# A change to a kernel

A Trainium2 kernel in raw Bass. Each change is traced through the code before it is run; then its result is given, and at the end why.

## The inputs

From the reference program:

~~~python
kernel_name = 'mk_macaron_d2_jaxref_r8_732c5c'
~~~

The reference program's inputs, by name, type and shape:

~~~text
L0_attn_hidden_states: float32 [16, 256, 128]
L0_attn_qkv_w: float32 [384, 128]
L0_attn_qkv_b: float32 [384]
L0_attn_r_w1: float32 [32, 128]
L0_attn_r_b1: float32 [32]
L0_attn_r_w2: float32 [16, 32]
L0_attn_r_b2: float32 [16]
L0_ffn_W: float32 [128, 128]
L0_ffn_b: float32 [128]
L0_ffn_V_r: float32 [128, 32]
L0_ffn_C: float32 [128, 32]
L1_attn_Wq: float32 [128, 128]
L1_attn_Wk: float32 [128, 128]
L1_attn_Wv: float32 [128, 128]
L1_attn_Wo: float32 [128, 128]
L1_attn_bo: float32 [128]
L1_attn_Aq: float32 [16, 128]
L1_attn_Bq: float32 [128, 16]
L1_attn_Ak: float32 [16, 128]
L1_attn_Bk: float32 [128, 16]
L1_attn_Av: float32 [16, 128]
L1_attn_Bv: float32 [128, 16]
L1_attn_Ao: float32 [16, 128]
L1_attn_Bo: float32 [128, 16]
L1_ffn_Wr: float32 [128, 32]
L1_ffn_br: float32 [32]
L1_ffn_Wg_s: float32 [128, 64]
L1_ffn_bg_s: float32 [64]
L1_ffn_Wu_s: float32 [128, 64]
L1_ffn_bu_s: float32 [64]
L1_ffn_Wd_s: float32 [64, 128]
L1_ffn_bd_s: float32 [128]
L1_ffn_Wg: float32 [32, 128, 64]
L1_ffn_bg: float32 [32, 64]
L1_ffn_Wu: float32 [32, 128, 64]
L1_ffn_bu: float32 [32, 64]
L1_ffn_Wd: float32 [32, 64, 128]
L1_ffn_bd: float32 [32, 128]
~~~

## The kernel

This version passes the check below. Parts that the changes do not touch are left out, as marked.

~~~python
import concourse.bass as bass
from concourse import mybir
from contextlib import ExitStack
F32 = mybir.dt.float32
F16 = mybir.dt.float16
ALU = mybir.AluOpType
ACT = mybir.ActivationFunctionType
AX = mybir.AxisListType
P = 128
BATCH, SEQ, DIM = 16, 256, 128
TILES = BATCH * SEQ // P
TPB = SEQ // P
HEADS, HD = 16, 8
LANES = 4
GROUPS = HEADS // LANES
# ... lines 16 to 18 left out
EXPERTS, TOPK, INTER = 32, 8, 64
PAIRS = EXPERTS // 2
# ... lines 21 to 24 left out
WS = 32.0
ROW_MASK, ROW_MAX = 24, 25
UNITS = PAIRS + 1
TPS = 4
WIDE = TPS * P
SUPERS = TILES // TPS
RING = 4
LAG = 3
LO_ROW = 32
B_FFN, B_V, B_O = range(3)
HALF_LAG = 4
def wait(eng, sem, n):
    if isinstance(n, int) and n <= 0:
        return
    eng.wait_ge(sem, n)
def program(nc, io):
    ctx = ExitStack()
    with ctx:
        def sb(name, shape, dt=F32):
            return ctx.enter_context(nc.sbuf_tensor(name, shape, dt))
        def sem(name):
            return ctx.enter_context(nc.semaphore(name))
# ... lines 47 to 54 left out
        ident = sb("ident", [P, P])
        ones16 = sb("ones16", [P, P], F16)
        biases = sb("biases", [P, 3, DIM], F16)
        PS = ctx.enter_context(nc.psum_tensor("PS", [P, 8, 512], F32))
# ... lines 59 to 79 left out
        lora_raw = sb("lora_raw", [P, 4, DIM])
# ... lines 81 to 87 left out
        stacks = sb("stacks", [P, 4 * GROUPS * SEQ], F16)
        qs, ks = (stacks[:, i * 2 * GROUPS * SEQ:(i + 1) * 2 * GROUPS * SEQ].rearrange(
            "p (b v q) -> p b v q", b=2, v=GROUPS) for i in range(2))
        k_lanes_flat = w_wide[:, 1, :, :].bitcast(F16)[:, 0:8, :].rearrange("p a b -> p (a b)")
        k_lanes = k_lanes_flat.rearrange("p (b v j q) -> p b v j q", b=2, v=GROUPS, j=LANES)
        drop_row = sb("drop_row", [P, 2, SEQ], F16)
        mz = sb("mz", [P, TPB, GROUPS, P], F16)
# ... lines 95 to 98 left out
        att = sb("att", [P, 2, TPB, DIM])
        attT = sb("attT", [P, SEQ])
        wg_hi = sb("wg_hi", [P, UNITS, P], F16)
        wg_lo = sb("wg_lo", [P, UNITS, P], F16)
        wu_hi = sb("wu_hi", [P, UNITS, P], F16)
        wu_lo = sb("wu_lo", [P, UNITS, P], F16)
        wd_hi = sb("wd_hi", [P, UNITS, P], F16)
        wd_lo = sb("wd_lo", [P, UNITS, P], F16)
        wr_raw = sb("wr_raw", [P, EXPERTS])
# ... lines 108 to 114 stand in the diff
        logits = sb("logits", [P, TPS, EXPERTS])
        ranked = sb("ranked", [P, TPS, EXPERTS])
# ... lines 117 to 131 stand in the diff
        s_load = sem("s_load")
        s_rload = sem("s_rload")
        s_eps = sem("s_eps")
        s_late = sem("s_late")
        s_x = [sem(f"s_x{i}") for i in range(3)]
        s_out = sem("s_out")
        s_vzero = sem("s_vzero")
# ... lines 139 to 148 left out
        s_scaled = sem("s_scaled")
# ... lines 150 to 194 left out
        s_split = sem("s_split")
        s_split_lo = sem("s_split_lo")
        s_wl = sem("s_wl")
# ... lines 198 to 203 left out
        s_th = sem("s_th")
        s_aff = sem("s_aff")
        s_rank = sem("s_rank")
        s_wv = sem("s_wv")
        s_ws = sem("s_ws")
# ... lines 209 to 214 stand in the diff
        s_u = sem("s_u")
        s_silu = sem("s_silu")
        s_gw = sem("s_gw")
# ... lines 218 to 223 stand in the diff
        s_dT_ps = sem("s_dT_ps")
        s_mup = sem("s_mup")
        def stats(dve, tile0, n, done=s_stat):
            dve.drain()
            for t in range(n):
# ... lines 229 to 233 left out
            nc.vector.tensor_copy(moments[:, bass.ds(tile0, n), :], bnmv[:, 0:n, :]).then_inc(done, 1)
        def rstds(pool, tile0, n, g, par, counts=(s_stat, s_veps, s_rstd)):
            moments_known, eps_added, done = counts
            pool.wait_ge(moments_known, g + 1)
            nc.gpsimd.tensor_tensor(var_eps[:, par, 0:n], moments[:, bass.ds(tile0, n), 1], epsilon[:, 0:n],
                                    ALU.add).then_inc(eps_added, 1)
            pool.wait_ge(eps_added, g + 1)
            nc.gpsimd.tensor_tensor(rstd[:, bass.ds(tile0, n)], var_eps[:, par, 0:n],
                                    minus_half[:, 0:n], ALU.pow).then_inc(done, 1)
        def zero_lanes(engine):
            engine.memset(w_wide[:, 1, 0:PAIRS // 2, :], 0.0).then_inc(s_km0, 1)
# ... lines 245 to 253 left out
        def apply_ln(dve, b, par, g):
            wait(dve, s_xnT_ps, g - 1)
# ... lines 256 to 265 left out
        def apply_wide(engine, ops, n, par, before):
            wait(engine, s_xps, before + n - 1)
# ... lines 268 to 272 left out
        X_BANK = 6
        def wide_transposes(pe, n, par, before):
            g = before + n
            pe.wait_ge(s_xap, g + 1)
            wait(pe, s_wT, g)
# ... lines 278 to 280 left out
        def wide_high(act, n, par, before):
            act.wait_ge(s_xps, before + n + 1)
            nc.scalar.copy(x_hi[:, par, :], PS[:, X_BANK, :]).then_inc(s_xhi, 1)
        def wide_low(dve, n, par, before):
            dve.wait_ge(s_xhi, before + n + 1)
            nc.vector.tensor_tensor(x_lo[:, par, :], PS[:, X_BANK, :], x_hi[:, par, :],
                                    ALU.subtract).then_inc(s_xlo, 1)
        def first_rows(dve, ln0, st, wide_done=0):
            dve.wait_ge(s_rstd, st)
            wait(dve, s_xps, wide_done)
# ... lines 291 to 298 left out
        def ffn0():
            g0, st0, ln0 = BATCH, n_st[0], n_ln[0]
            def transpose_step(pe, b, par):
                g = ln0 + b
                pe.wait_ge(s_xn, g + 1)
                wait(pe, s_xT, g - 1)
# ... lines 305 to 307 left out
            def product_step(pe, b, par):
                g = ln0 + b
                pe.wait_ge(s_xT, g + 1)
                wait(pe, s_xup, g0 + b - 1)
# ... lines 312 to 316 left out
            def update_step(dve, b, par):
                dve.wait_ge(s_ffn, g0 + b + 1)
                x2 = X[:, bass.ds(b * TPB, TPB), :]
                nc.vector.scalar_tensor_tensor(x2, PS[:, 2 + par, 0:SEQ].rearrange("p (t h) -> p t h", t=TPB),
                                               0.5, x2, ALU.mult, ALU.add).then_inc(s_xup, 1)
                stats(dve, b * TPB, TPB)
            def copy_step(act, b, par):
                g = ln0 + b
                act.wait_ge(s_xnT_ps, g + 1)
                wait(act, s_ffn, g0 + b - 1)
                nc.scalar.copy(xT[:, par, :], PS[:, par, 0:SEQ]).then_inc(s_xT, 1)
            with nc.Block() as block:
                @block.vector
                def _(dve):
# ... lines 331 to 339 left out
                def _(pe):
# ... lines 341 to 353 left out
                def _(act):
# ... lines 355 to 361 left out
                def _(pool):
# ... lines 363 to 367 left out
        def front():
# ... lines 369 to 374 left out
            with nc.Block() as block:
                @block.sync
                def _(sp):
                    cuts = (0, 2 * TPB, 8 * TPB, TILES)
                    def x_piece(i):
                        sp.dma_start(X[:, cuts[i]:cuts[i + 1], :], x_dram[:, cuts[i]:cuts[i + 1], :]).then_inc(s_x[i], 16)
                    x_piece(0)
                    for dst, src in early:
                        sp.dma_start(dst[:], src).then_inc(s_load, 16)
                    sp.wait_ge(s_bias, 1)
                    for row in (0, LO_ROW):
                        sp.dma_start(bias_raw[row:row + 1], io["biases"]).then_inc(s_bias_in, 16)
                    x_piece(1), x_piece(2)
                    sp.wait_ge(s_const, 1)
                    for dst, src in router_table:
                        sp.dma_start(dst[:], src).then_inc(s_rload, 16)
                    for dst, src in late:
# ... lines 392 to 398 stand in the diff
                    sp.dma_start(dropped_dram.rearrange("(h p) k -> p h k", p=P),
                                 dropped[:, :, :]).then_inc(s_drop_out, 16)
                    sp.wait_ge(s_drop_out, 16)
                @block.gpsimd
                def _(pool):
                    nc.gpsimd.memset(minus_half[:], -0.5).then_inc(s_eps, 1)
                    nc.gpsimd.memset(epsilon[:], EPS).then_inc(s_eps, 1)
                    for s in (s_att0, s_aT_ps, s_dT, s_dT_ps, s_proj):
# ... lines 407 to 418 left out
                    for t in range(BATCH, BATCH + 3):
                        pool_step(t, t % 2, False, True)
                    zero_lanes(nc.gpsimd)
                    nc.gpsimd.memset(drop_row[:], 0.0).then_inc(s_drop_zero, 1)
                    nc.gpsimd.memset(vp[:], 0.0).then_inc(s_vzero, 1)
# ... lines 424 to 430 stand in the diff
                    nc.gpsimd.tensor_tensor(wr[:, 1, :], wr_raw[:], wr[:, 0, :], ALU.subtract).then_inc(s_split_lo, 1)
                    for i, (hi, lo, w) in enumerate(zip(his, los, raws)):
                        pool.wait_ge(s_split, 2 + i)
                        nc.gpsimd.tensor_tensor(lo[:], w, hi[:], ALU.subtract).then_inc(s_split_lo, 1)
                @block.vector
                def _(dve):
                    nc.vector.memset(bias_raw, 0.0).then_inc(s_bias, 1)
                    nc.vector.memset(r_w2pad[:], 0.0).then_inc(s_const, 1)
                    nc.vector.memset(ones16[:], 1.0).then_inc(s_const, 1)
                    def apply_step(b, par, first_tile, ready, transposed, done):
                        wait(dve, ready, b + 1)
                        wait(dve, transposed, b - 1)
                        for i in range(TPB):
                            T = b * TPB + i
                            last = nc.vector.tensor_scalar(xn[:, par, first_tile + i, :], X[:, T, :],
                                                           moments[:, bass.ds(T, 1), 0], rstd[:, bass.ds(T, 1)],
                                                           ALU.subtract, ALU.mult)
                        last.then_inc(done, 1)
                    def dve_step(t, par):
# ... lines 450 to 453 left out
                        if 3 <= t <= BATCH + 2:
# ... lines 455 to 457 left out
                            nc.vector.scalar_tensor_tensor(x2, PS[:, FO + 1 - par, 0:SEQ].rearrange("p (t h) -> p t h", t=TPB),
                                                           0.5, x2, ALU.mult, ALU.add).then_inc(s_xup, 1)
# ... lines 460 to 467 left out
                    low = slice(LO_ROW, LO_ROW + 1)
                    nc.vector.tensor_tensor(biases[low], bias_raw[low], biases[low], ALU.subtract).then_inc(s_bias, 1)
                    dve.wait_ge(s_eff_ps, 1)
                    nc.vector.tensor_copy(ffn0_eff[:], PS[:, H, 0:DIM]).then_inc(s_eff, 1)
# ... lines 472 to 479 left out
                    def find(h, r):
# ... lines 481 to 484 left out
                        wait(dve, s_taken[h], r)
# ... lines 486 to 493 left out
                        nc.vector.match_replace(z[:, h, :], top8[:, h, :], z[:, h, :], NEG).then_inc(s_taken[h], 1)
                    for r in range(full + 1 + HALF_LAG):
                        find(0, r), find(1, r - HALF_LAG)
                        strike(0, r), strike(1, r - HALF_LAG)
                    for h in range(2):
# ... lines 499 to 504 stand in the diff
                                                       lora_raw[:, i, :], ALU.mult, ALU.add).then_inc(s_lora, 1)
                @block.tensor
                def _(pe):
                    pe.wait_ge(s_load, 16 * len(early))
                    nc.tensor.matmul(PS[:, H, 0:DIM], ffn0_vT[:], ffn0_cT[:], start=True, stop=False)
                    nc.tensor.matmul(PS[:, H, 0:DIM], ident[:], ffn0_wT[:], start=False, stop=True).then_inc(s_eff_ps, 1)
                    def transposes(b, tile0, bank, ready, free, done):
                        pe.wait_ge(ready, b + 1)
                        wait(pe, free, b - 1)
                        for i in range(TPB):
                            last = nc.tensor.transpose(PS[:, bank + b % 2, i * P:(i + 1) * P],
                                                       xn[:, b % 2, tile0 + i, :], ident[:])
                        last.then_inc(done, 1)
                    def product(b):
# ... lines 519 to 523 left out
                        wait(pe, s_xup, b - 1)
# ... lines 525 to 529 left out
                    def hidden(b):
# ... lines 531 to 533 left out
                        wait(pe, s_h1, b - 1)
# ... lines 535 to 542 left out
                    for t in range(1, BATCH + 8):
# ... lines 544 to 551 left out
                        if t - 5 in range(BATCH):
                            if t - 5 == 0:
                                pe.wait_ge(s_eff, 1)
                            wait(pe, s_h1, t - 6)
# ... lines 556 to 562 left out
                def _(act):
                    def copy(b, dst, bank, ready, used, done):
                        act.wait_ge(ready, b + 1)
                        wait(act, used, b - 1)
                        nc.scalar.copy(dst[:, b % 2, :], PS[:, bank + b % 2, 0:SEQ]).then_inc(done, 1)
                    def rectify(b):
                        act.wait_ge(s_h1_ps, b + 1)
                        wait(act, s_z_ps, b - 1)
                        nc.scalar.activation(h1[:, b % 2, :], PS[0:RRANK, H + b % 2, SEQ:2 * SEQ], ACT.Relu,
                                             bias=r_b1[:, 0:1]).then_inc(s_h1, 1)
                    def scores_of(h):
                        act.wait_ge(s_z_ps, (h + 1) * half_rows)
                        nc.scalar.activation(z[:, h, :], PS[:, Z + h, 0:SEQ], ACT.Identity,
                                             bias=r_b2[:, 0:1]).then_inc(s_z, 1)
                    for t in range(1, BATCH + 7):
                        if t - 1 in range(BATCH):
                            copy(t - 1, xT, F, s_xnT_ps, s_ffn, s_xT)
                        if t - 6 in range(BATCH):
                            rectify(t - 6)
                        if t - 5 in range(BATCH):
                            copy(t - 5, r_xT, H, s_rxnT_ps, s_h1_ps, s_rxT)
# ... lines 584 to 597 stand in the diff
            def s1_bank(h):
                return S1 + (h % 3 if h < HEADS - 1 else 1)
            def s1_last(h):
                return {0: 4, 1: 2, 2: 4, HEADS - 1: 2}.get(h, 3)
            masked = layer == 0
# ... lines 603 to 639 left out
            def pe_s1(pe, n, par, h):
# ... lines 641 to 646 left out
                wait(pe, s_max, u - s1_last(h) + 1)
# ... lines 648 to 651 left out
            def pe_maxT(pe, n, half):
                pe.wait_ge(s_max, (a0 + n) * HEADS + (half + 1) * (HEADS // 2))
                bank = PS[:, MB + half, :].bitcast(F16)
# ... lines 655 to 659 left out
            def pe_s2(pe, c, par, h):
# ... lines 661 to 664 left out
                wait(pe, s_exp, u - 1)
# ... lines 666 to 699 left out
            def pe_step(pe, n, c, par, has_next, has_ahead, has_cur, has_old):
                cp = 1 - par
# ... lines 702 to 721 left out
                if has_old:
                    wait(pe, s_norm, norms - 1)
# ... lines 724 to 745 left out
                if has_cur:
                    wait(pe, s_norm, norms)
# ... lines 748 to 791 left out
            def act_hi(act, n):
                act.wait_ge(s_qk_ps, a0 + n + 1)
                wait(act, s_stack_ps, 4 * (a0 + n))
# ... lines 795 to 798 left out
            def act_xT(act, n, par):
                act.wait_ge(s_xnT_ps, ln0 + n + 1)
                wait(act, s_v_ps, a0 + n - 1)
                nc.scalar.copy(xT[:, par, :], PS[:, MB, 0:SEQ]).then_inc(s_xT, 1)
            def q_copy(act, n, par, half):
                act.wait_ge(s_stack_ps, 4 * (a0 + n) + (Q0, Q1)[half] + 1)
                wait(act, s_s2, (a0 + n - 2) * HEADS + (half + 1) * (HEADS // 2))
                nc.scalar.activation(qs[:, par, 2 * half:2 * half + 2, :],
                                     PS[:, MB + 1, :].rearrange("p (v q) -> p v q", v=2), ACT.Identity,
                                     bias=lane_bias[:, 0:1]).then_inc(s_qst, 1)
            def act_step(act, n, c, par, has_next, has_ahead, has_cur, has_old):
                cp = 1 - par
                o = c - 1
                def exps(*hs):
                    if not has_cur:
                        return
                    for h in hs:
                        u = (a0 + c) * HEADS + h
                        act.wait_ge(s_s2, u + 1)
                        if h % LANES == 0:
                            wait(act, s_av, 4 * (a0 + c) + h // LANES - 1)
                        nc.scalar.activation(probs[:, h % 8, :, :], PS[:, S2 + h % 2, :].rearrange("p (t q) -> p t q", t=TPB),
                                             ACT.Exp, scale=SCORE_SCALE).then_inc(s_exp, 1)
                def out_copy(row, v):
                    g = 4 * (a0 + row) + v
                    act.wait_ge(s_av, g + 1)
                    wait(act, s_oT, g - 1)
                    nc.scalar.copy(o_sb[:, v % 2, :], PS[:, OB, 0:SEQ]).then_inc(s_o, 1)
# ... lines 827 to 833 left out
                if has_next:
                    act.wait_ge(s_v_ps, a0 + n + 1)
                    wait(act, s_av, 4 * (a0 + n - 1))
# ... lines 837 to 842 left out
                if has_old and not masked:
                    act.wait_ge(s_aT_ps, c + 1)
                    act.wait_ge(s_proj, c)
                    nc.scalar.copy(attT[:], PS[:, MB + 1, 0:SEQ]).then_inc(s_aT, 1)
# ... lines 847 to 869 left out
            def k_copy(dve, n, par, half):
                dve.wait_ge(s_stack_ps, 4 * (a0 + n) + (K0, K1)[half] + 1)
                wait(dve, s_km[half][par], spread(n, par) - 64)
                nc.vector.tensor_scalar(ks[:, par, 2 * half:2 * half + 2, :],
                                        PS[:, MB, :].rearrange("p (v q) -> p v q", v=2), lane_bias[:, 1:2],
                                        None, ALU.add).then_inc(s_kst, 1)
            def dve_step(dve, n, c, par, has_next, has_ahead, has_cur, has_old):
                cp = 1 - par
                o = c - 1
                def reduces(*hs):
                    if not has_next:
                        return
                    for h in hs:
# ... lines 883 to 885 left out
                        if h % (HEADS // 2) == 0:
                            wait(dve, s_mT, 2 * (a0 + n - 1) + h // (HEADS // 2) + 1)
                        nc.vector.tensor_reduce(mz[:, :, v, 32 * j + ROW_MAX], PS[:, s1_bank(h), :].rearrange("p (t k) -> p t k", t=TPB),
                                                AX.X, ALU.max).then_inc(s_max, 1)
                def norm(row, v, buf):
# ... lines 891 to 893 left out
                    wait(dve, s_norm, g - 1)
# ... lines 895 to 899 left out
                    nc.vector.tensor_tensor(r, T[:, :, :, 0:HD],
                                            rec[:, v % 2, :, :].unsqueeze(3).broadcast_to([P, TPB, LANES, HD]),
                                            ALU.mult).then_inc(s_norm, 1)
                def add_maxima(row, buf, half):
# ... lines 904 to 906 left out
                    nc.vector.tensor_tensor(q, q, m, ALU.add).then_inc(s_madd, 1)
# ... lines 908 to 926 left out
                if has_old and not masked:
                    dve.wait_ge(s_proj, c + 1)
                    x2 = X[:, bass.ds(o * TPB, TPB), :]
                    nc.vector.tensor_tensor(x2, x2, PS[:, MB + 1, 0:SEQ].rearrange("p (t h) -> p t h", t=TPB),
                                            ALU.add).then_inc(s_att1, 1)
# ... lines 932 to 964 left out
            with nc.Block() as block:
                @block.tensor
                def _(pe):
# ... lines 968 to 976 left out
                def _(act):
# ... lines 978 to 984 left out
                def _(dve):
# ... lines 986 to 992 left out
                def _(pool):
                    def pool_sum(pool, b, par):
                        pool.wait_ge(s_norm, 4 * (a0 + b) + 4)
                        x2 = X[:, bass.ds(b * TPB, TPB), :]
                        nc.gpsimd.tensor_tensor(x2, x2, att[:, par, :, :], ALU.add).then_inc(s_att0, 1)
# ... lines 998 to 1009 left out
                def _(sp):
                    def load(b, par):
                        wait(sp, s_stack_ps, 4 * (a0 + b - 1))
                        sp.dma_start(drop_row[0:HEADS, par, :], dropped_dram[bass.ds(b * HEADS, HEADS), :])\
                            .then_inc(s_drop_in[par], 16)
                    def spread_k(b, par):
                        for half in range(2):
                            wait(sp, s_s2, (a0 + b - 1) * HEADS if half else (a0 + b - 2) * HEADS + HEADS // 2)
                            sp.wait_ge(s_kst, (a0 + b + 1) * 2 if half else (a0 + b - 2) * 2 + 5)
# ... lines 1019 to 1023 left out
                    if masked:
                        sp.wait_ge(s_drop_zero, 1)
                        load(0, 0), load(1, 1)
                    sp.wait_ge(s_km0, layer + 1)
# ... lines 1028 to 1035 left out
        def experts(turn):
            st0, m0 = n_st[0], turn * SUPERS
            def pe_logits(pe, n, par):
                g = m0 + n
                pe.wait_ge(s_xlo, g + 1)
                for t in range(TPS):
                    o = PS[:, X_BANK, t * EXPERTS:(t + 1) * EXPERTS]
                    parts = [(a, b) for a in (x_hi, x_lo) for b in range(2)]
                    for i, (a, b) in enumerate(parts):
                        last = nc.tensor.matmul(o, a[:, par, t * P:(t + 1) * P], wr[:, b, :], start=(i == 0),
# ... lines 1046 to 1090 stand in the diff
                    last = nc.tensor.transpose(PS[:, 7, t * P:(t + 1) * P], downT[:, t * P:(t + 1) * P], ident[:])
                last.then_inc(s_dT_ps, 1)
            def pe_step(pe, n, c, o, par, has_next, has_cur, has_old):
                cp = 1 - par
                for k in range(UNITS):
                    if has_cur:
                        pe_unit(pe, c, cp, k)
                    if has_cur and has_next and k == 0:
                        wide_transposes(pe, n, par, m0)
                    if k < LAG:
                        if has_old:
                            pe_down(pe, o, par, UNITS - LAG + k)
                    elif has_cur:
                        pe_down(pe, c, cp, k - LAG)
                    if k == LAG and has_old:
                        pe_biases(pe, o, par)
                    if k == LAG + 1 and has_old:
# ... lines 1108 to 1127 stand in the diff
                            wait(act, s_hid, u - UNITS + 1)
                        nc.scalar.activation(gate_shared if k == 0 else gate, gate, ACT.Silu,
                                             bias=m_bg[0:m, e:e + 1], scale=1.0 / WS).then_inc(s_silu, 1)
                        if k >= 1:
                            high(c, cp, k - 1)
                    if k == 0 and has_old:
                        high(o, par, UNITS - 1)
                    if k == 1 and has_cur and has_next:
                        wide_high(act, n, par, m0)
# ... lines 1137 to 1151 stand in the diff
                if not has_cur and has_old and turn == 0:
                    first_rows(dve, n_ln[0], st0 + 1, SUPERS)
# ... lines 1154 to 1161 stand in the diff
                                dve.wait_ge(s_wide[cp][(k - 1) // 4], (turn * SUPERS + (c - cp) + 2) * 16)
# ... lines 1163 to 1173 stand in the diff
                        dve.wait_ge(s_dT_ps, m0 + o + 2)
                        x4 = X[:, bass.ds(o * TPS, TPS), :]
                        nc.vector.scalar_tensor_tensor(x4, PS[:, 7, :].rearrange("p (t h) -> p t h", t=TPS),
                                                       0.5 / (WS * WS), x4, ALU.mult, ALU.add).then_inc(s_mup, 1)
                    if k == LAG + 2 and has_old and turn == 0:
                        stats(dve, o * TPS, TPS)
                    if has_next and k == 3:
                        dve.wait_ge(s_lg_ps, g + 1)
                        nc.vector.tensor_tensor(logits[:], PS[:, X_BANK, 0:TPS * EXPERTS].rearrange("p (t e) -> p t e", t=TPS),
                                                m_br[:].unsqueeze(1).broadcast_to([P, TPS, EXPERTS]),
                                                ALU.add).then_inc(s_lg, 1)
                    if has_next and k == 4:
                        dve.drain()
                        for t in range(TPS):
                            nc.vector.max(best[:, t, :], logits[:, t, :])
                    if has_next and k == 5:
                        dve.drain()
                        for t in range(TPS):
                            last = nc.vector.match_replace(ranked[:, t, :], best[:, t, :], logits[:, t, :], NEG)
                        last.then_inc(s_rank, 1)
                    if has_next and k == 6:
                        dve.wait_ge(s_rank, g + 1)
# ... lines 1196 to 1226 stand in the diff
                        nc.gpsimd.tensor_scalar(aff[:], aff[:], 0.5, 0.5, ALU.mult, ALU.add).then_inc(s_aff, 1)
# ... lines 1228 to 1241 stand in the diff
                for q in range(4):
                    wait(sp, s_gw, (m0 + n - 2) * PAIRS + 4 * q + 4)
                    for e in range(2):
                        sp.dma_start(w_wide[64 * e:64 * e + 64, par, 4 * q:4 * q + 4, :],
                                     rows_of[e, 4 * q:4 * q + 4, :].partition_broadcast(INTER))\
                            .then_inc(s_wide[par][q], 16)
            def store(sp, o):
                sp.wait_ge(s_mup, m0 + o + 1)
                sp.dma_start(out_dram[:, bass.ds(o * TPS, TPS), :], X[:, bass.ds(o * TPS, TPS), :]).then_inc(s_out, 16)
# ... lines 1251 to 1267 left out
            with nc.Block() as block:
                @block.tensor
                def _(pe):
                    run(lambda *a: pe_step(pe, *a), pe)
                @block.scalar
                def _(act):
                    run(lambda *a: act_step(act, *a), act)
                @block.vector
                def _(dve):
# ... lines 1277 to 1279 left out
                def _(pool):
# ... lines 1281 to 1283 left out
                def _(sp):
# ... lines 1285 to 1291 left out
                    if turn == 1:
                        for o in range(SUPERS - 2, SUPERS):
                            store(sp, o)
                        sp.wait_ge(s_out, 16 * SUPERS)
# ... lines 1296 to 1303 left out
def layout(inp):
# ... lines 1305 to 1327 left out
    for v in range(GROUPS):
        for j in range(LANES):
            drop[v * LANES + j, v, 32 * j + ROW_MASK] = 1
            for d in range(HD):
                src = (v * LANES + j) * HD + d
                for copy, (q, k) in enumerate(((0, 2), (1, 2), (0, 3))):
                    sel[src, q, v, 32 * j + copy * HD + d] = 1
                    sel[src, k, v, 32 * j + copy * HD + d] = 1
# ... lines 1336 to 1338 left out
    f["ident16"] = np.eye(128, dtype=np.float16)
    def cols(we, ws):
        w = np.zeros((128, UNITS, 128), np.float32)
        w[:, :PAIRS] = we.transpose(1, 0, 2).reshape(128, PAIRS, 128)
        w[:, PAIRS, :INTER] = ws
        return w
    def column(be, bs):
# ... lines 1346 to 1361 stand in the diff
def kernel(**inputs):
    import concourse.bacc as _bacc
    from concourse import mybir as _mybir
    from concourse.bass_utils import run_bass_kernel_spmd as _run
    nc = _bacc.Bacc("TRN2", target_bir_lowering=False, num_devices=1)
# ... lines 1367 to 1374 left out
~~~

## The check

Each version is built for the chip and then run in the instruction-level simulator with its race detector on. The run must end, and the outputs must be finite and agree with the reference within bounds. A version can fail by a data race, a semaphore race, a deadlock, NaN or inf, wrong values, a read of memory that it has not written, or a refusal by the build. The simulator fills memory that was never written with NaN and refuses most reads of bytes that still belong to an earlier tile. The race detector takes semaphore waits and drains, with what follows from them, as order. Queue order serves between TensorE's matmuls and transposes, except in the row-tile case below; on another engine it does not order a compute instruction's write after an earlier compute instruction's read, whatever the distance. It also counts as data races, when nothing orders them, two engines on one PSUM bank and 32-partition quadrant, reads included; two matmuls from different row tiles of one tiling mode into one bank and quadrant; and two Pool instructions in which different Q7 cores both read or both write the same 16 partitions, the cores being counted from each operand's start partition. A wait on an engine's compute instruction covers its earlier compute instructions. Most reads of SBUF or PSUM bytes last written under another tensor's name are refused, padding included.

## Change 1, to the kernel above

~~~diff
--- before.py
+++ after.py
@@ -108,7 +108,9 @@
         wr = sb("wr", [P, 2, EXPERTS], F16)
         m_bg = sb("m_bg", [P, UNITS])
         m_bu = sb("m_bu", [P, UNITS])
-        m_bd = sb("m_bd", [EXPERTS + 1, DIM])
+        m_bd = sb("m_bd", [P, DIM])
+        m_bd16 = sb("m_bd16", [P, DIM], F16)
+        m_bds = sb("m_bds", [P, 1])
         m_br = sb("m_br", [P, EXPERTS])
         x_hi = sb("x_hi", [P, 2, WIDE], F16)
         x_lo = sb("x_lo", [P, 2, WIDE], F16)
@@ -117,15 +119,17 @@
         aff = sb("aff", [P, TPS, EXPERTS])
         best = sb("best", [P, TPS, TOPK])
         wsum = sb("wsum", [P, TPS])
-        w_tok = sb("w_tok", [P, TPS, EXPERTS])
-        wT = sb("wT", [EXPERTS + 1, 2, WIDE])
+        w_tok = sb("w_tok", [P, TPS, 4 * EXPERTS])
+        w_high = sb("w_high", [P, TPS, EXPERTS], F16)
+        wT = sb("wT", [EXPERTS, 2, WIDE])
         w_dram = nc.dram_tensor("w_scratch", (SUPERS, EXPERTS, WIDE), F32, kind="Internal").ap()
         gate_pair = probs[:].rearrange("p (i r) t q -> p i r (t q)", i=2)
         gw = gate_pair[:, 1, :, :]
-        gate_shared = lora_raw[0:INTER].rearrange("p i c -> p (i c)")
+        gate_shared = lora_raw[INTER:P].rearrange("p i c -> p (i c)")
         hid = sb("hid", [P, RING + 1, WIDE])
         hid_hi = sb("hid_hi", [P, RING + 1, WIDE], F16)
         hid_lo = stacks[:, 0:(RING + 1) * WIDE].rearrange("p (r q) -> p r q", r=RING + 1)
+        w_parts = stacks[:, (RING + 1) * WIDE:(RING + 3) * WIDE].rearrange("p (i q) -> p i q", i=2)
         downT = z[:].rearrange("p h k -> p (h k)")
         x_dram = io["x"].rearrange("b (t p) h -> p (b t) h", p=P)
         out_dram = io["out"].rearrange("b (t p) h -> p (b t) h", p=P)
@@ -209,6 +213,7 @@
         s_w = sem("s_w")
         s_wT_ps = sem("s_wT_ps")
         s_wT = sem("s_wT")
+        s_wT32 = sem("s_wT32")
         s_wst = [sem("s_wst0"), sem("s_wst1")]
         s_wide = [[sem(f"s_wide{i}{q}") for q in range(4)] for i in range(2)]
         s_g = sem("s_g")
@@ -218,6 +223,8 @@
         s_hid = sem("s_hid")
         s_hhi = sem("s_hhi")
         s_hlo = sem("s_hlo")
+        s_shlo = sem("s_shlo")
+        s_wparts = sem("s_wparts")
         s_down = sem("s_down")
         s_dsum = sem("s_dsum")
         s_dT = sem("s_dT")
@@ -392,7 +399,7 @@
                         sp.dma_start(dst[:], src).then_inc(s_late, 16)
                     for dst, name in zip(raws, ("wg", "wu", "wd")):
                         sp.dma_start(dst, io[name]).then_inc(s_wl, 16)
-                    for dst, name in ((wr_raw, "wr"), (m_bg, "bg"), (m_bu, "bu"), (m_bd, "bd")):
+                    for dst, name in ((wr_raw, "wr"), (m_bg, "bg"), (m_bu, "bu"), (m_bd, "bd"), (m_bds, "bds")):
                         sp.dma_start(dst[:], io[name]).then_inc(s_wl, 16)
                     sp.dma_start(m_br[:], io["br"].partition_broadcast(P)).then_inc(s_wl, 16)
                     sp.wait_ge(s_drop, 2)
@@ -424,7 +431,7 @@
                     nc.gpsimd.memset(mz[:], 0.0).then_inc(s_vzero, 1)
                     nc.gpsimd.memset(a_qk_bias[:, 1, :], 0.0).then_inc(s_vzero, 1)
                     pool.wait_ge(s_vzero, 3)
-                    nc.gpsimd.memset(wT[EXPERTS:EXPERTS + 1, :, :], 1.0).then_inc(s_vzero, 1)
+                    nc.gpsimd.memset(w_tok[:, :, 3 * EXPERTS:4 * EXPERTS], 0.0).then_inc(s_vzero, 1)
                     pool.wait_ge(s_vzero, 4)
                     nc.gpsimd.memset(vp[:, :, :, :, HD:HD + 1], 1.0).then_inc(s_vzero, 1)
                     pool.wait_ge(s_split, 1)
@@ -499,6 +506,9 @@
                         dve.wait_ge(s_taken[h], full + 1)
                         nc.vector.tensor_scalar(dropped[:, h, :], z[:, h, :], NEG, -MASKED, ALU.is_gt,
                                                 ALU.mult).then_inc(s_drop, 1)
+                    dve.wait_ge(s_split, 5)
+                    low = slice(2 * EXPERTS, 4 * EXPERTS)
+                    nc.vector.tensor_tensor(m_bd16[low], m_bd[low], m_bd16[low], ALU.subtract).then_inc(s_split_lo, 1)
                     dve.wait_ge(s_lora_ps, 1)
                     for i, w in enumerate((a_wqT[:, 1, :], a_wkT[:, 1, :], a_wvT[:, 1, :], a_woT[:])):
                         nc.vector.scalar_tensor_tensor(w, PS[:, 0, i * DIM:(i + 1) * DIM], 1.0 / LORA,
@@ -584,14 +594,17 @@
                         if t == half_rows + 7:
                             scores_of(0)
                     scores_of(1)
-                    act.wait_ge(s_wl, 8 * 16)
+                    act.wait_ge(s_wl, 9 * 16)
                     nc.scalar.copy(wr[:, 0, :], wr_raw[:]).then_inc(s_split, 1)
                     for i, (hi, w) in enumerate(zip(his, raws)):
                         nc.scalar.mul(w, w, WS).then_inc(s_scaled, 1)
                         act.wait_ge(s_scaled, i + 1)
                         nc.scalar.copy(hi[:], w).then_inc(s_split, 1)
                     nc.scalar.mul(m_bu[:], m_bu[:], WS).then_inc(s_scaled, 1)
+                    nc.scalar.mul(m_bds[:], m_bds[:], WS * WS).then_inc(s_scaled, 1)
                     nc.scalar.mul(m_bd[:], m_bd[:], WS * WS).then_inc(s_scaled, 1)
+                    act.wait_ge(s_scaled, 6)
+                    nc.scalar.copy(m_bd16[:], m_bd[:]).then_inc(s_split, 1)
         def attention(layer):
             st0, ln0, a0 = n_st[0], n_ln[0], layer * BATCH
             S1, S2, OB, MB = 0, 3, 5, 6
@@ -1046,45 +1059,51 @@
                                                 stop=(i == len(parts) - 1))
                 last.then_inc(s_lg_ps, 1)
             def pe_wT(pe, n):
-                pe.wait_ge(s_w, m0 + n + 1)
+                pe.wait_ge(s_wparts, 3 * (m0 + n) + 3)
                 for t in range(TPS):
-                    last = nc.tensor.transpose(PS[0:EXPERTS, 6, t * P:(t + 1) * P], w_tok[:, t, :], ident[:])
+                    last = nc.tensor.transpose(PS[:, X_BANK, t * P:(t + 1) * P], w_tok[:, t, :], ident[:])
                 last.then_inc(s_wT_ps, 1)
-            def rows(k):
-                return (INTER, PAIRS) if k == 0 else (P, k - 1)
+            def weights_of(k):
+                return PAIRS if k == 0 else k - 1
             def pe_unit(pe, c, par, k):
                 u = (m0 + c) * UNITS + k
                 bank = (par + k) % 2
-                m, e = rows(k)
+                e = weights_of(k)
                 if k == 0:
                     pe.wait_ge(s_xlo, m0 + c + 1)
                     gate_free = (s_gw, (m0 + c - 1) * PAIRS + PAIRS - 1)
                 elif k == 2:
-                    gate_free = (s_silu, u - 1)
+                    gate_free = (s_hid, u - 1)
                 else:
                     gate_free = (s_gw, (m0 + c) * PAIRS + max(k - 2, 0))
-                for ready, (free, count), lo_bank, hi_w, lo_w in ((s_g, gate_free, 0, wg_hi, wg_lo),
-                                                                  (s_u, (s_hid, u - 1), 2, wu_hi, wu_lo)):
+                gate = (s_g, gate_free, 0, wg_hi, wg_lo)
+                up = (s_u, (s_hid, u - 1), 2, wu_hi, wu_lo)
+                for ready, (free, count), lo_bank, hi_w, lo_w in ((gate,) if k == 0 else (gate, up)):
                     wait(pe, free, count)
-                    o = PS[0:m, lo_bank + bank, :]
-                    nc.tensor.matmul(o, hi_w[:, e, 0:m], x_hi[:, par, :], start=True, stop=False)
-                    nc.tensor.matmul(o, hi_w[:, e, 0:m], x_lo[:, par, :], start=False, stop=False)
-                    nc.tensor.matmul(o, lo_w[:, e, 0:m], x_hi[:, par, :], start=False, stop=True).then_inc(ready, 1)
+                    o = PS[:, lo_bank + bank, :]
+                    nc.tensor.matmul(o, hi_w[:, e, :], x_hi[:, par, :], start=True, stop=False)
+                    nc.tensor.matmul(o, hi_w[:, e, :], x_lo[:, par, :], start=False, stop=False)
+                    nc.tensor.matmul(o, lo_w[:, e, :], x_hi[:, par, :], start=False, stop=True).then_inc(ready, 1)
             def pe_down(pe, c, par, k):
                 u = (m0 + c) * UNITS + k
-                m, e = rows(k)
+                e = weights_of(k)
                 r = slot(k)
-                pe.wait_ge(s_hlo, u + 1)
+                o = PS[:, 4 + par, :]
                 if k == 0:
+                    pe.wait_ge(s_shlo, m0 + c + 1)
                     pe.wait_ge(s_dT, m0 + c)
-                o = PS[:, 4 + par, :]
-                nc.tensor.matmul(o, wd_hi[0:m, e, :], hid_hi[0:m, r, :], start=(k == 0), stop=False)
-                nc.tensor.matmul(o, wd_hi[0:m, e, :], hid_lo[0:m, r, :], start=False, stop=False)
-                nc.tensor.matmul(o, wd_lo[0:m, e, :], hid_hi[0:m, r, :], start=False, stop=False).then_inc(s_down, 1)
+                    nc.tensor.matmul(o, wd_hi[:, e, :], hid_hi[:, r, :], start=True, stop=False)
+                    nc.tensor.matmul(o, wd_lo[:, e, :], hid_hi[:, r, :], start=False, stop=False).then_inc(s_down, 1)
+                    return
+                pe.wait_ge(s_hlo, (m0 + c) * PAIRS + k)
+                nc.tensor.matmul(o, wd_hi[:, e, :], hid_hi[:, r, :], start=False, stop=False)
+                nc.tensor.matmul(o, wd_hi[:, e, :], hid_lo[:, r, :], start=False, stop=False)
+                nc.tensor.matmul(o, wd_lo[:, e, :], hid_hi[:, r, :], start=False, stop=False).then_inc(s_down, 1)
             def slot(k):
                 return RING if k == 0 else (k - 1) % RING
             def pe_biases(pe, o, par):
-                nc.tensor.matmul(PS[:, 4 + par, :], m_bd[:], wT[:, par, :], start=False, stop=True).then_inc(s_dsum, 1)
+                nc.tensor.matmul(PS[:, 4 + par, :], m_bd16[:], w_parts[:, par, :], start=False,
+                                 stop=True).then_inc(s_dsum, 1)
             def pe_dT(pe, o):
                 pe.wait_ge(s_dT, m0 + o + 2)
                 for t in range(TPS):
@@ -1108,20 +1127,20 @@
                         pe_dT(pe, o)
                     if k == 2 and has_next:
                         pe_logits(pe, n, par)
-                    if k == 10 and has_next:
+                    if k == 11 and has_next:
                         pe_wT(pe, n)
             def act_step(act, n, c, o, par, has_next, has_cur, has_old):
                 cp = 1 - par
                 def high(c_, p_, k):
                     u = (m0 + c_) * UNITS + k
-                    m, _ = rows(k)
+                    m = INTER if k == 0 else P
                     act.wait_ge(s_hid, u + 1)
                     wait(act, s_down, u - RING + 1)
                     nc.scalar.copy(hid_hi[0:m, slot(k), :], hid[0:m, slot(k), :]).then_inc(s_hhi, 1)
                 for k in range(UNITS):
                     if has_cur:
                         u = (m0 + c) * UNITS + k
-                        m, e = rows(k)
+                        m, e = INTER if k == 0 else P, weights_of(k)
                         act.wait_ge(s_g, u + 1)
                         gate = PS[0:m, (cp + k) % 2, :]
                         if k == 0:
@@ -1137,15 +1156,16 @@
                     if k == LAG and has_old:
                         act.wait_ge(s_dsum, m0 + o + 1)
                         act.wait_ge(s_dT_ps, m0 + o + 1)
-                        nc.scalar.copy(downT, PS[:, 4 + par, :]).then_inc(s_dT, 1)
+                        nc.scalar.activation(downT, PS[:, 4 + par, :], ACT.Identity, bias=m_bds[:, 0:1]).then_inc(s_dT, 1)
                     if k == 4 and has_next:
                         act.wait_ge(s_lg, m0 + n + 1)
                         nc.scalar.activation(aff[:], logits[:], ACT.Tanh, scale=0.5).then_inc(s_th, 1)
-                    if k == 10 and has_next:
+                    if k == 11 and has_next:
                         act.wait_ge(s_wT_ps, m0 + n + 1)
                         wait(act, s_wst[par], (n - par) * 8)
                         wait(act, s_dsum, m0 + n - 1)
-                        nc.scalar.copy(wT[0:EXPERTS, par, :], PS[0:EXPERTS, 6, :]).then_inc(s_wT, 1)
+                        nc.scalar.copy(wT[:, par, :], PS[0:EXPERTS, X_BANK, :]).then_inc(s_wT32, 1)
+                        nc.scalar.copy(w_parts[:, par, :], PS[:, X_BANK, :]).then_inc(s_wT, 1)
             def dve_step(dve, n, c, o, par, has_next, has_cur, has_old):
                 cp = 1 - par
                 g = m0 + n
@@ -1154,8 +1174,7 @@
                 for k in range(UNITS):
                     if has_cur:
                         u = (m0 + c) * UNITS + k
-                        m, e = rows(k)
-                        r = slot(k)
+                        e, r = weights_of(k), slot(k)
                         dve.wait_ge(s_silu, u + 1)
                         if k >= 1:
                             if (k - 1) % 4 == 0:
@@ -1163,11 +1182,17 @@
                             nc.vector.tensor_tensor(gw[:, r, :], PS[:, (cp + k) % 2, :], w_wide[:, cp, k - 1, :],
                                                     ALU.mult).then_inc(s_gw, 1)
                             dve.wait_ge(s_gw, (m0 + c) * PAIRS + k)
-                        dve.wait_ge(s_u, u + 1)
-                        wait(dve, s_hlo, u - RING + 1)
-                        nc.vector.scalar_tensor_tensor(hid[0:m, r, :], PS[0:m, 2 + (cp + k) % 2, :], m_bu[0:m, e:e + 1],
-                                                       gate_shared if k == 0 else gw[:, r, :], ALU.add,
-                                                       ALU.mult).then_inc(s_hid, 1)
+                            dve.wait_ge(s_u, (m0 + c) * PAIRS + k)
+                            wait(dve, s_hlo, (m0 + c) * PAIRS + k - RING)
+                            nc.vector.scalar_tensor_tensor(hid[:, r, :], PS[:, 2 + (cp + k) % 2, :], m_bu[:, e:e + 1],
+                                                           gw[:, r, :], ALU.add, ALU.mult).then_inc(s_hid, 1)
+                        else:
+                            nc.vector.scalar_tensor_tensor(hid[0:INTER, r, :], PS[INTER:P, cp % 2, :], m_bu[INTER:P, e:e + 1],
+                                                           gate_shared, ALU.add, ALU.mult).then_inc(s_hid, 1)
+                        if k == 1:
+                            dve.wait_ge(s_hhi, u)
+                            nc.vector.tensor_tensor(hid_hi[INTER:P, RING, :], hid[0:INTER, RING, :], hid_hi[0:INTER, RING, :],
+                                                    ALU.subtract).then_inc(s_shlo, 1)
                     if k == 1 and has_cur and has_next:
                         wide_low(dve, n, par, m0)
                     if k == LAG + 1 and has_old:
@@ -1196,31 +1221,28 @@
                         dve.wait_ge(s_aff, g + 1)
                         nc.vector.scalar_tensor_tensor(ranked[:], ranked[:], NEG, aff[:], ALU.is_le,
                                                        ALU.mult).then_inc(s_wv, 1)
-                    if has_next and k == 7:
                         dve.wait_ge(s_wv, g + 1)
                         nc.vector.tensor_reduce(wsum[:], ranked[:], AX.X, ALU.add).then_inc(s_ws, 1)
-                    if has_next and k == 8:
+                    if has_next and k == 7:
                         dve.wait_ge(s_ws, 3 * g + 2)
                         nc.vector.reciprocal(wsum[:], wsum[:]).then_inc(s_ws, 1)
-                    if has_next and k == 9:
+                    if has_next and k == 8:
                         dve.wait_ge(s_ws, 3 * g + 3)
                         wait(dve, s_wT_ps, g)
-                        nc.vector.tensor_tensor(w_tok[:], ranked[:], wsum[:].unsqueeze(2).broadcast_to([P, TPS, EXPERTS]),
+                        nc.vector.tensor_tensor(w_tok[:, :, 0:EXPERTS], ranked[:], wsum[:].unsqueeze(2).broadcast_to([P, TPS, EXPERTS]),
                                                 ALU.mult).then_inc(s_w, 1)
             def pool_step(pool, n, c, o, par, has_next, has_cur, has_old):
                 cp = 1 - par
                 g = m0 + n
                 def low(c_, k):
-                    u = (m0 + c_) * UNITS + k
-                    m, _ = rows(k)
                     r = slot(k)
-                    pool.wait_ge(s_hhi, u + 1)
-                    nc.gpsimd.tensor_tensor(hid_lo[0:m, r, :], hid[0:m, r, :], hid_hi[0:m, r, :],
+                    pool.wait_ge(s_hhi, (m0 + c_) * UNITS + k + 1)
+                    nc.gpsimd.tensor_tensor(hid_lo[:, r, :], hid[:, r, :], hid_hi[:, r, :],
                                             ALU.subtract).then_inc(s_hlo, 1)
                 for k in range(UNITS):
                     if k == 0 and has_old:
                         low(o, UNITS - 1)
-                    if k >= 1 and has_cur:
+                    if k >= 2 and has_cur:
                         low(c, k - 1)
                     if has_next and k == 4:
                         pool.wait_ge(s_th, g + 1)
@@ -1228,14 +1250,23 @@
                     if has_next and k == 7:
                         pool.wait_ge(s_ws, 3 * g + 1)
                         nc.gpsimd.tensor_scalar(wsum[:], wsum[:], 1e-9, None, ALU.add).then_inc(s_ws, 1)
+                    if has_next and k == 9:
+                        w = w_tok[:, :, 0:EXPERTS]
+                        pool.wait_ge(s_w, g + 1)
+                        nc.gpsimd.tensor_scalar(w_high[:], w, 1.0, None, ALU.mult).then_inc(s_wparts, 1)
+                        nc.gpsimd.tensor_scalar(w_tok[:, :, 2 * EXPERTS:3 * EXPERTS], w, 1.0, None, ALU.mult)\
+                            .then_inc(s_wparts, 1)
+                        pool.wait_ge(s_wparts, 3 * g + 1)
+                        nc.gpsimd.tensor_tensor(w_tok[:, :, EXPERTS:2 * EXPERTS], w, w_high[:],
+                                                ALU.subtract).then_inc(s_wparts, 1)
                     if k == LAG + 3 and has_old and turn == 0:
                         rstds(pool, o * TPS, TPS, st0 + o, par)
                     if k == UNITS - 3 and has_next and n + 1 < SUPERS:
                         apply_wide(pool, nc.gpsimd, n + 1, cp, m0)
             def sp_step(sp, n, par):
-                sp.wait_ge(s_wT, m0 + n + 1)
+                sp.wait_ge(s_wT32, m0 + n + 1)
                 done = (turn * SUPERS + (n - par) + 2) * 8
-                sp.dma_start(w_dram[bass.ds(n, 1), :, :].rearrange("a e t -> (a e) t"), wT[0:EXPERTS, par, :])\
+                sp.dma_start(w_dram[bass.ds(n, 1), :, :].rearrange("a e t -> (a e) t"), wT[:, par, :])\
                     .then_inc(s_wst[par], 16)
                 sp.wait_ge(s_wst[par], done)
                 rows_of = w_dram[bass.ds(n, 1), :, :].rearrange("a (k e) t -> e (a k) t", e=2)
@@ -1346,16 +1377,20 @@
         w = np.zeros((128, UNITS), np.float32)
         w[:, :PAIRS] = be.reshape(PAIRS, 128).T
         w[:INTER, PAIRS] = bs
+        w[INTER:, PAIRS] = bs
         return w
     f["wg"] = cols(a["L1_ffn_Wg"], a["L1_ffn_Wg_s"])
+    f["wg"][:, PAIRS, INTER:] = a["L1_ffn_Wu_s"]
     f["wu"] = cols(a["L1_ffn_Wu"], a["L1_ffn_Wu_s"])
     wd = np.zeros((128, UNITS, 128), np.float32)
     wd[:, :PAIRS] = a["L1_ffn_Wd"].reshape(PAIRS, 128, 128).transpose(1, 0, 2)
     wd[:INTER, PAIRS] = a["L1_ffn_Wd_s"]
+    wd[INTER:, PAIRS] = a["L1_ffn_Wd_s"]
     f["wd"] = wd
     f["bg"] = column(a["L1_ffn_bg"], a["L1_ffn_bg_s"])
     f["bu"] = column(a["L1_ffn_bu"], a["L1_ffn_bu_s"])
-    f["bd"] = np.concatenate([a["L1_ffn_bd"], a["L1_ffn_bd_s"].reshape(1, -1)])
+    f["bd"] = np.concatenate([a["L1_ffn_bd"]] * 3 + [np.zeros((EXPERTS, DIM), np.float32)])
+    f["bds"] = c(a["L1_ffn_bd_s"].reshape(-1, 1))
     f["wr"] = c(a["L1_ffn_Wr"])
     f["br"] = c(a["L1_ffn_br"])
     return f
~~~

### Trace

1. The hunks in order.
- Buffers: `m_bd` becomes [P, DIM]. `m_bd16`, `m_bds`, `w_high` are new. `w_tok` grows to 128 columns per tile, and `wT` loses its ones row. `gate_shared` moves to rows 64..127 of `lora_raw`. `w_parts` is `stacks` columns 2560..3583.
- Semaphores: `s_wT32`, `s_shlo`, `s_wparts`.
- Front: `bds` load, zero memset of `w_tok[:, :, 96:128]`, `m_bd16` low half on DVE, ACT scaling and cast, `s_wl` wait 9*16.
- Experts PE: 128-row `pe_wT` into bank 6, fused gate and up at k=0, new counts for `s_u`, `s_hlo`, `s_shlo`, fp16 `pe_biases`.
- Experts ACT: biased `downT`, two copies at k=11. DVE: k=0 and k=1 branches, routing moved earlier. Pool: `low` from k=2, weight parts at k=9. SP: waits `s_wT32`.
- Layout: Wu_s beside Wg_s, doubled Wd_s and shared biases, tripled bd, bds.

2. Front counts. The `s_wl` loads are 3 raws + 5 named + `m_br` = 9, so 9*16 is right. `s_scaled`: 3 + `m_bu` + `m_bds` + `m_bd` = 6, and the cast waits 6. `s_split`: 1+3+1 = 5, and DVE waits 5. Can DVE hang there? ACT needs only the loads and `scores_of`; SP issues those loads before `sp.wait_ge(s_drop, 2)`, and the DVE wait comes after its `s_drop` increments. Nothing printed in that chain needs `s_lora`.

3. `s_split_lo` now has increments from Pool and DVE. A printed wait on it does not exist; lines left out cannot be judged. `s_vzero` still reaches 4 before its wait and 5 after.

4. Shapes and space. `w_parts` ends at (4+3)*512 = 3584, below 4*4*256 = 4096, and starts where `hid_lo` ends (2560). `bd` is 3*32+32 = 128 rows; `bds` is 128x1. Growth is about 2 KB per partition; the total cannot be formed from the printed lines.

5. Fused unit k=0. Columns 0..63 of `wg[:, 16]` give gate, 64..127 give up, both scaled by 32. ACT reads `PS[0:64, bank]` and writes `gate_shared` at partition 64. DVE reads `PS[INTER:P, cp % 2]`, `m_bu[INTER:P]` and `gate_shared`. Both SBUF operands start at 64, so the quadrant hazard of two SBUF inputs in the Trainium skill's VectorE page is absent. One PSUM input is legal. `column` fills rows 64.. with bs, so the bias is right.

6. Does DVE read the up half before PE finished, or while ACT is in the bank? DVE waits `s_silu` u+1, ACT waited `s_g` u+1: both ordered. The bank is next written at k=2 with `gate_free = (s_hid, u - 1)`: for tile 0, u=2 and the wait is 1, which is `hid(0)`. For tile 1, u=19 and the wait is 18 = 17+1. The k=1 write waits for `s_gw` 16*(m0+c), so the previous tile's k=16, whose bank is the same, is read. The k=0 write waits for the previous tile's gw(15), the last user of that bank.

7. `s_u`: 16 increments per tile. Tile 0, k=1 waits 1; tile 1, k=1 waits 17; last k=16 waits 16*(m0+c)+16. Up banks: k=1 waits `s_hid` 17*(m0+c), k=3 waits base+2, meaning `hid(1)`. Matches.

8. `s_hlo`: Pool `low` runs for k=1..16. DVE slot reuse: k=5 waits base+1, `low(1)`; k=1 of tile 1 waits 13, `low(13)`, slot 12%4=0. PE waits base+k. All right.

9. The shared low half. At k=1, `dve.wait_ge(s_hhi, u)` has u=17(m0+c)+1, exactly `high(0)`. ACT issues `high(0)` after silu(1), and that needs PE unit 1, which needs nothing from DVE beyond `s_gw` and `s_hid` of the previous tile. `high(0)` also waits `s_down` base-3, i.e. down(13) of the previous tile, issued by PE at that tile's k=16. No cycle.

10. Reuse around slot 4. Question: the k=0 branch lost the `s_hlo` wait, so what orders the new `hid[0:64, 4]` write after DVE's own earlier subtract read? Queue order does not serve. At k=2 DVE waits `s_gw` of gw(2), issued after the subtract, so that wait covers it. ACT's read is covered by the old `s_hhi` wait. The `hid_hi[64:128, 4]` overwrite against PE's old read goes through `s_hhi` from an ACT copy that waited `s_down`. ACT's overwrite of rows 0..63 waits `s_hid` of the new `hid(0)`, later than the DVE subtract. RAW: `hid(0)` precedes the k=1 `s_gw` wait.

11. `pe_down` k=0 reads all 128 rows of `hid_hi` slot 4: high in 0..63, low in 64..127, with Wd_s in both halves. The sum is (wd_hi + wd_lo)*(hi + lo). `s_shlo` m0+c+1 covers DVE and, through it, ACT.

12. Routing weights. DVE k=6 reduce gives `s_ws` 3g+1, Pool k=7 gives 3g+2, DVE reciprocal 3g+3, product at k=8 gives `s_w`. Pool at k=7 first needs `low(6)`, hence `high(6)`, hence `hid(6)` and down(2); all are issued before DVE blocks at its k=7. Pool k=9 makes 3 increments, and the subtract waits 3g+1. PE at k=11 first needs down(8), i.e. `low(8)`, Pool's first item at k=9. No loop of waits.

13. Overwrites: DVE's next `w_tok` write waits `s_wT_ps` g, and PE behind that waited `s_wparts` 3g, so Pool's reads are finished. Pool's next `w_high` write waits `s_w`, itself behind that. All Pool operands start at partition 0, so each 16-partition group keeps one core. All 128 columns are written before the transpose, 96..127 by the front memset.

14. Bank 6 now uses all four quadrants at `pe_wT`. DVE's logits read is ahead of the `s_w` product, ACT's `wide_high` read is behind `s_xlo`. The next `wide_transposes` waits `s_wT` g, set on the second copy, which covers the first one too.

15. Does `pe_biases` see `w_parts`? SP now waits only on `s_wT32`, so the old path through `w_wide` no longer covers the second copy. For old tiles up to SUPERS-2 the `s_wT` wait in `wide_transposes` covers. For the last tile, PE waited `s_hlo` of that tile, Pool waited its `s_hhi`, and that ACT copy comes after the `w_parts` copy on ACT; a wait on an engine's compute instruction covers its earlier compute instructions. Overwriting: `wait(act, s_dsum, m0 + n - 1)` is tile n-2's increment.

16. Values: rows of `w_parts` are hi(w), lo(w), hi(w), 0; `m_bd16` is hi, hi, lo, 0. This is the three-term product with 1024*bd. `m_bds` times 1024 is added per DIM partition in `downT`, then 0.5/1024 is applied. Correct.

17. No fault is found. The riskiest new access is the last tile's `pe_biases` read of `w_parts`, closed by `pe.wait_ge(s_hlo, (m0 + c) * PAIRS + k)` through ACT's later `s_hhi`. Next is the slot 4 reuse, closed by the `s_gw` wait. Residual doubt lies in the unseen SBUF total and unseen uses of `s_split_lo`. The forecast is a pass.

Verdict before the run: it passes the check (chance of passing: 84 in 100).

### Result

The version passed the check.

## Why change 1 passed

A near version failed with a data race:

~~~text
RaceCondition: Serialization hazard (Pool instruction with Q7 core 4 reading SBUF partitions 64-79 then Pool instruction with Q7 core 0 reading SBUF partitions 64-79): the earlier instruction is Pool instruction #82 and engine Pool is only synchronized with Pool instructions through #77 when the current instruction issues; two Q7 cores both reading, or both writing, the same 16 SBUF partitions at the same time can corrupt data and hang the Pool engine (seen on trn2 hardware). Make the Pool engine wait for the earlier instruction's completion before it issues the current one.
Earlier instruction:
[cut]
~~~

From that version to this one:

~~~diff
--- before.py
+++ after.py
@@ -440,7 +440,4 @@
                         pool.wait_ge(s_split, 2 + i)
                         nc.gpsimd.tensor_tensor(lo[:], w, hi[:], ALU.subtract).then_inc(s_split_lo, 1)
-                    pool.wait_ge(s_split, 5)
-                    low = slice(2 * EXPERTS, 4 * EXPERTS)
-                    nc.gpsimd.tensor_tensor(m_bd16[low], m_bd[low], m_bd16[low], ALU.subtract).then_inc(s_split_lo, 1)
                 @block.vector
                 def _(dve):
@@ -510,4 +507,7 @@
                         nc.vector.tensor_scalar(dropped[:, h, :], z[:, h, :], NEG, -MASKED, ALU.is_gt,
                                                 ALU.mult).then_inc(s_drop, 1)
+                    dve.wait_ge(s_split, 5)
+                    low = slice(2 * EXPERTS, 4 * EXPERTS)
+                    nc.vector.tensor_tensor(m_bd16[low], m_bd[low], m_bd16[low], ALU.subtract).then_inc(s_split_lo, 1)
                     dve.wait_ge(s_lora_ps, 1)
                     for i, w in enumerate((a_wqT[:, 1, :], a_wkT[:, 1, :], a_wvT[:, 1, :], a_woT[:])):
~~~

The easiest place to break is the in-place low half of the bias table, `m_bd16[low]` with `low = slice(2 * EXPERTS, 4 * EXPERTS)`, so partitions 64 to 127. The near version ran it as `nc.gpsimd.tensor_tensor(m_bd16[low], ...)` right after the `lo[:]` subtractions, whose operands start at partition 0.

The deciding rule comes from the check and the message: Q7 cores are counted from the operand's start partition, and two cores must not both read the same 16 partitions unordered. A start of 64 gives core 0 partitions 64-79; a start of 0 gives them to core 4. The message reports exactly those cores. Its earlier instruction, Pool #82, is likely one of the `lo[:]` subtractions, since the pair is cut.

The near version's `pool.wait_ge(s_split, 5)` does not help. `s_split` is raised by ScalarE copies, and none of the printed ScalarE lines before them waits for those subtractions. Pool was synchronized only through #77.

Here the subtraction is `nc.vector.tensor_tensor(m_bd16[low], m_bd[low], m_bd16[low], ALU.subtract)`, so no second Pool instruction exists. `dve.wait_ge(s_split, 5)` still orders it after the scaled table and its cast, and all its operands start at partition 64. The new Pool work in `experts` starts at partition 0 throughout.

On a chip. No chip run of this version is shown, and a pass in the simulator leaves that open.

The trace in hindsight. Steps 10 and 15 closed the riskiest orders with the right lines: the `s_gw` wait for slot 4, and the `s_hlo` chain for the last tile's `w_parts`. Step 2 recounts correctly (9 loads, `s_scaled` 6, `s_split` 5). Step 13 applied the Pool core rule, but only to the operands in `experts`. The trace never asked why the 64-row subtraction in the front block sits on VectorE, which is what the near run shows to matter. The pass settles, for the simulator, step 17's doubts about the unseen SBUF total and unseen uses of `s_split_lo`. Step 3 left those uses open for want of printed lines.

To carry over. When a change adds a partial-partition operation beside full-height Pool instructions, compare start partitions: on Pool a different start changes which core serves each 16 partitions, so where different cores would both read or both write the same 16 partitions it needs a wait that covers the earlier Pool instruction's completion or an explicit drain, and a wait on another engine's semaphore serves only if it implies that completion.
